# A change to a kernel

A Trainium2 kernel in raw Bass. Each change is traced through the code before it is run; then its result is given, and at the end why.

## The inputs

From the reference program:

~~~python
kernel_name = 'mk_adj_preln_d4_adj_512_2d96b9'
~~~

The reference program's inputs, by name, type and shape:

~~~text
x: float32 [3327, 512]
adj: int32 [3327, 3327]
L0_gnn_W_self: float32 [512, 512]
L0_gnn_b_self: float32 [512]
L0_gnn_W_nb: float32 [512, 512]
L0_gnn_b_nb: float32 [512]
L0_gnn_W_comb: float32 [1024, 512]
L0_gnn_b_comb: float32 [512]
L1_gnn_W: float32 [8, 512, 64]
L1_gnn_a: float32 [8, 128]
L2_gnn_W: float32 [4, 128, 128]
L2_gnn_a: float32 [4, 256]
L3_gnn_W: float32 [512, 512]
L3_gnn_a1: float32 [512]
L3_gnn_a2: float32 [512]
~~~

## The kernel

This version passes the check below. Parts that the changes do not touch are left out, as marked.

~~~python
import concourse.bass as bass
from concourse import mybir
from contextlib import ExitStack
N, D, P = 3327, 512, 128
NT = 26
LAST = N - (NT - 1) * P
NEG = -9000000000000000.0
HEADS = [1, 8, 4, 1]
FP32 = mybir.dt.float32
I32 = mybir.dt.int32
BF16 = mybir.dt.bfloat16
FP16 = mybir.dt.float16
# ... lines 13 to 16 left out
NK = 16
# ... lines 18 to 21 left out
HALF = 256
ROW = 2 * HALF + 8
# ... lines 24 to 34 stand in the diff
PAIRS = {1: 0, 2: 0, 3: 0, 4: 1, 5: 2, 6: 2, 7: 3, 8: 3, 14: 6}
def units(l, t):
# ... lines 37 to 49 stand in the diff
        self.nc, self.ctx, self.prefix = nc, ctx, prefix
    def __missing__(self, name):
# ... lines 52 to 59 left out
    def wait(self):
        if self.n:
            self.e.wait_ge(self.sem, self.n)
def rows(t):
    return min(P, N - t * P)
def pieces(t):
    return [(0, P)] if t < NT - 1 else [(0, 112), (112, LAST)]
# ... lines 67 to 73 stand in the diff
            for k in range(SLOTS[t]):
                before[l, s, k] = held[at]
                held[at] = (l, s, k)
                at += 1
    return base, before
def dense(nc, ctx, g, dr):
    f, WE, st, ident = g["f"], g["WE"], g["small"], g["ident"]
    S = Signals(nc, ctx, "n_")
    ps, ps2 = g["psum"][:, 0, :], g["psum"][:, 1, :]
    brow, ones = g["brow"], g["ones"]
    hT = f(0, 4 * N).rearrange("p (k n) -> p k n", n=N)
    WH = f(13312, NT * D).rearrange("p (t o) -> p t o", o=D)
    base = 13312 * 2
    DB, U = f(base, N), f(base + 3328, N)
    ADJ = f(base + 6656, N).bitcast(I32)
    V = f(base + 9984, N)
    PT = f(base + 13312, NT * P).rearrange("p (t i) -> p t i", i=P)
    WDB = f(base + 13312, 4 * P).rearrange("p (k i) -> p k i", i=P)
    assert base + 13312 + NT * P <= g["arena_words"]
    XT, YT, VT, H, HT, BI = (f(base + D * k, D) for k in range(6))
# ... lines 94 to 104 left out
    def sync(e):
        def at(i):
# ... lines 107 to 123 left out
        for l in range(4):
            NH, F = HEADS[l], D // HEADS[l]
# ... lines 126 to 162 left out
    def tensor(e):
        def product(w, n):
            for k in range(4):
                last = e.matmul(ps[:, 0:n], HT[:, k * P:(k + 1) * P], w(k), start=k == 0, stop=k == 3)
            return last
        for l in range(4):
            NH, F = HEADS[l], D // HEADS[l]
# ... lines 170 to 172 left out
            with e.Fori(0, NT):
                got(e, "tensor_turn")
                for k in range(4):
                    last = e.transpose(ps[:, k * P:(k + 1) * P], H[:, k * P:(k + 1) * P], ident)
# ... lines 177 to 184 left out
            for h in range(NH):
                if l:
                    for q, (j, n) in enumerate(columns):
                        got(e, "tensor_turn")
                        for k in range(4):
                            last = e.matmul(ps[:, 0:n], WDB[:, k, :], hT[:, k, j:j + n], start=k == 0, stop=k == 3)
                        last.then_inc(S["vector_turn"], 1)
                with e.Fori(0, NT):
                    for c, js in groups:
                        got(e, "tensor_turn")
                        for j, n in js:
                            last = e.transpose(ps[0:n, (j - c) * P:(j - c + 1) * P], U[:, j * P:j * P + n], ident)
# ... lines 197 to 202 left out
    def vector(e):
# ... lines 204 to 221 left out
        for l in range(4):
            NH, F = HEADS[l], D // HEADS[l]
# ... lines 224 to 245 left out
            for h in range(NH):
                if l:
                    got(e, "vector_turn")
                    e.tensor_copy(WDB, WE[:, l - 1, :, h:h + 1].broadcast_to([P, 4, P])).then_inc(S["tensor_turn"], 1)
                    for q, (j, n) in enumerate(columns):
                        got(e, "vector_turn")
                        after = "tensor_turn" if q < len(columns) - 1 else "sync_turn"
                        e.tensor_copy(DB[:, j:j + n], ps[:, 0:n]).then_inc(S[after], 1)
                with e.Fori(0, NT):
# ... lines 255 to 270 left out
                    for c, js in groups:
                        got(e, "vector_turn")
                        full = [j for j, n in js if n == P]
                        last = e.tensor_copy(PT[:, c:c + len(full), :], ps[:, 0:len(full) * P].rearrange("p (t i) -> p t i", i=P))
                        for j, n in js[len(full):]:
                            last = e.tensor_copy(PT[0:n, j, :], ps[0:n, (j - c) * P:(j - c + 1) * P])
# ... lines 277 to 293 left out
    return dict(sync=sync, tensor=tensor, vector=vector, scalar=scalar)
def edges(nc, ctx, g, dr):
    f, psum = g["f"], g["psum"]
    ident, WE = g["ident"], g["WE"]
    S = Signals(nc, ctx, "s_")
    g["flag_set"] = S["flag"]
    at = [0]
# ... lines 301 to 307 left out
    X = take(NT * D, ("p (t o) -> p t o", dict(o=D)))
    WLF = [take(4 * WIDE) for _ in range(2)]
    W0 = [w[:, 0:4 * D].rearrange("p (k o) -> p k o", k=4) for w in WLF]
    WL = [w.rearrange("p (k a o) -> p k a o", k=4, a=2) for w in WLF]
# ... lines 312 to 314 left out
    IDX, IDP, NID = take(NT * NK, by_tile(NK), U32), take(NT * NK, by_tile(NK), U32), take(NT, None, U32)
# ... lines 316 to 319 left out
    COUNT, FOUND, DEG, RDEG, CAP = (take(NT) for _ in range(5))
    HS = take(4 * NT, ("p (k t) -> p k t", dict(k=4)))
    B3, ones16 = take(HALF, None, BF16), take(P // 2, None, BF16)
# ... lines 323 to 332 left out
    hsum, mrow, fl, LONE = take(4), take(ROW), take(5), take(NT - 1)
    small = [take(20) for _ in range(2)]
    HH = [take(D) for _ in range(2)]
    H, SQ = HH
    HT = [take(D, ("p (k i) -> p k i", dict(k=4))) for _ in range(2)]
    WO = [take(WIDE) for _ in range(2)]
    ring = at[0]
    GB = take(NS * WIDE, ("p (n o) -> p n o", dict(o=WIDE)))
    after = at[0]
    at[0] = ring
    S1, S2, PA, PB = (take(4 * D, ("p (k o) -> p k o", dict(k=4))) for _ in range(4))
    MARK += [take(NSEG * PART // 2, None, FP16) for _ in range(2)]
    RAW2 = take(D)
    ADJ = [take(NSEG * SEG)]
# ... lines 347 to 352 stand in the diff
    assert at[0] <= g["arena_words"], at[0]
    at[0] = after
    XV = [take(2 * D) for _ in range(NX)]
    E = [take(NK * 8) for _ in range(2)]
    most, rden = take(16), take(16)
    Y = [take(D) for _ in range(2)]
    assert at[0] <= g["arena_words"], at[0]
# ... lines 360 to 363 left out
    p_num = [psum[:, 2, :], psum[:, 3, :], psum[:, 0, :]]
    p_wh, p_sc = psum[:, 6:8, 0:HALF + 8], psum[:, 5, 0:16]
    first = [(1.7, ("turn", 0))] + [(3.5, ("mix", 0, k)) for k in range(4)] + [(3.5, ("bias", 0))]
# ... lines 367 to 369 left out
    total, spent = sum(w for w, _ in work), 0.0
    JOBS = [[] for _ in range(NT + 1)]
    for w, job in work:
        spent += w
        JOBS[next(t for t in range(NT + 1) if t == NT or spent <= total * (t + 1) / 26)].append(job)
    JOBS[18].append(("turn", 3))
# ... lines 376 to 378 left out
    BASE, BEFORE = places()
    SETS, SET_OF, at_set = {}, {}, 0
# ... lines 381 to 397 stand in the diff
        e.wait_ge(S[name + "_0"], 16 * n)
        if t == NT - 1:
            e.wait_ge(S[name + "_1"], 16)
    def start_pieces(e, name, t, dst, src):
# ... lines 402 to 418 stand in the diff
        else:
            e.wait_ge(S["y"], s + 1)
    def ht_of(m, t):
        return HT[m % 2] if m >= NT else X[:, t, :].rearrange("p (k i) -> p k i", k=4)
# ... lines 423 to 427 left out
    def wait_products(e, m):
        if m < NT:
            e.wait_ge(S["own_self"], m + 1)
        else:
# ... lines 432 to 438 stand in the diff
    def sync(e):
        def load_adj(t):
            if t >= 3:
                e.wait_ge(S["mark"], t - 2)
# ... lines 443 to 446 left out
        def load_x(k):
            a, b = GROUPS[k]
            b = min(b, NT - 1)
            e.dma_start(X[:, a:b, :], dr["x"][a * P:b * P, :].rearrange("(t p) o -> p t o", p=P)).then_inc(S[f"x{k}"], 16)
            if k == 2:
                e.wait_ge(S["setup"], SETUP["xpad"])
                t = NT - 1
                start_pieces(e, "xc", t, lambda a, b: X[a:b, t, :], lambda a, b: dr["x"][t * P + a:t * P + b, :])
        def wl(i):
# ... lines 456 to 459 left out
            for a in range(2):
                e.dma_start(WL[i][:, :, a, 0:HALF], src[:, :, a, :]).then_inc(S[f"wl{i}"], 16)
# ... lines 462 to 471 left out
        for l, p in enumerate((32, 64, 64, 96)):
            e.dma_start(dr["T"][l][N + 1:N + 2, :], mrow[p:p + 1, :]).then_inc(S["empty_row"], 16)
            if l:
                e.dma_start(dr["T"][l][N:N + 1, :], mrow[0:1, :]).then_inc(S["zero"], 16)
# ... lines 476 to 480 left out
        e.wait_ge(S["mark"], NT - 1)
        for n in range(6):
            l, s = divmod(n, 2)
            l, NH = l + 1, HEADS[l + 1]
            F = D // NH
# ... lines 486 to 489 left out
            e.dma_start(AB[n].rearrange("p (h o) -> p h o", h=NH), src.broadcast_to([P, NH, F])).then_inc(S["ab"], 16)
        for a, b in [(0, (NT - 1) * P)] + [((NT - 1) * P + a, (NT - 1) * P + b) for a, b in pieces(NT - 1)]:
            e.dma_start(dr["XV"][a:b, D:2 * D], dr["x"][a:b, :]).then_inc(S["x_kept"], 16)
# ... lines 493 to 500 left out
        for l in range(4):
            if l == 1:
                wait_products(e, 2 * NT - 1)
# ... lines 504 to 510 stand in the diff
                    e.dma_start(dr["T"][l + 1][t * P + a:t * P + b, :], buf[a:b, 0:ROW]).then_inc(S["stored_end" if q else f"stored{s % 2}"], 16)
            if l < 2:
                e.wait_ge(S["mrow"], l + 1)
                e.dma_start(dr["T"][l + 1][N:N + 1, :], mrow[0:1, :]).then_inc(S["mean_out"], 16)
            elif l == 2:
                e.wait_ge(S["hsum"], 3)
                e.dma_start(dr["T"][3][N, 0:D].rearrange("(k p) -> p k", p=P), hsum, allow_slow_non_contiguous=True).then_inc(S["mean_out"], 16)
                e.dma_start(dr["T"][3][N:N + 1, D:ROW], mrow[0:1, HALF:HALF + 8]).then_inc(S["mean_out"], 16)
# ... lines 519 to 522 left out
    def tensor(e):
# ... lines 524 to 529 left out
        def turn(which):
            src = PA
            e.wait_ge(S["w3" if which == 3 else f"pa{which}"], 16)
            e.wait_ge(S["setup"], SETUP["ident"])
# ... lines 534 to 542 left out
        def bias(which):
# ... lines 544 to 546 left out
            for c in range(4):
                last = e.matmul(p_bias[0:1, :], g["bcol"][:, c:c + 1], w[:, c, :], start=which == 0 and c == 0, stop=False)
            last.then_inc(S["bias_mm"], 1)
            if which:
                e.wait_ge(S["bcomb"], 16)
                e.wait_ge(S["setup"], SETUP["ones"])
                e.matmul(p_bias[0:1, :], g["ones"][0:1, 0:1], g["brow"][0:1, 1, :], start=False, stop=True).then_inc(S["bias_sum"], 1)
        def turn_rows(src, n, m):
# ... lines 555 to 559 left out
            for k in range(4):
                last = e.transpose(to[:, k * P:k * P + n], src[0:n, k * P:(k + 1) * P], ident[0:n, 0:n])
            last.then_inc(S["tr"], 1)
        def node_tr(t, m, src=None):
            e.wait_ge(S["h"], m + 1)
            turn_rows((HH[m % 2] if m < NT else H) if src is None else src, rows(t), m)
        def own(t, part):
# ... lines 567 to 575 left out
            for k in (2 * part, 2 * part + 1):
                last = e.matmul(p_own[t % 2][0:n, :], ht_of(t, t)[:, k, 0:n], W0[0][:, k, :], start=k == 0, stop=k == 3)
            if part:
                last.then_inc(S["own_nb"], 1)
# ... lines 580 to 586 stand in the diff
                e.wait_ge(S["b3"], 3 * 16)
                e.wait_ge(S["setup"], SETUP["ones16"])
# ... lines 589 to 595 left out
            e.matmul(p_own[s % 2][0:n, :], ones16[0:3, 0:n], B3[0:3, :], start=False, stop=True).then_inc(S["own_self"], 1)
# ... lines 597 to 605 left out
        for t in range(NT + 1):
            for job in JOBS[t]:
                do(job)
            if t == NT - 3:
                e.wait_ge(S["kinds"], 1)
                e.wait_ge(S["setup"], SETUP["ones"])
                e.wait_ge(S["bias_row"], 1)
                e.matmul(p_before, UPPER, KIND, start=True, stop=True)
                e.matmul(p_count, g["ones"], KIND, start=True, stop=True).then_inc(S["counts"], 1)
# ... lines 615 to 621 stand in the diff
                if s == 0:
                    e.wait_ge(S[f"wl{l}"], 32)
                    e.wait_ge(S["we"], 2)
# ... lines 625 to 628 left out
            for a in range(2):
                last = e.matmul(p_wh[0:n, a, :], ht[:, k, 0:n], WL[l][:, k, a, :], start=k == 0, stop=k == 3)
# ... lines 631 to 637 stand in the diff
                e.wait_ge(S["ht"], 4 * m + k + 1)
# ... lines 639 to 645 stand in the diff
                    e.wait_ge(S["own_row"], NT)
# ... lines 647 to 653 stand in the diff
            for a in range(2):
                for k in range(4):
# ... lines 656 to 675 stand in the diff
                    if l == 1 and k < 4 and 0 <= r - 4 < NT:
                        products(l, r - 4, k)
                if l == 2 and 0 <= r - 4 < NT:
# ... lines 679 to 687 stand in the diff
                e.wait_ge(S["w_end"], 16)
# ... lines 689 to 692 left out
            for k in range(4):
                last = e.matmul(p_num[s % 3][0:n, :], HT[m % 2][:, k, 0:n], W0[0][:, k, :], start=k == 0, stop=k == 3)
            last.then_inc(S["proj"], 1)
    def scalar(e):
# ... lines 697 to 709 left out
        def bias(which):
# ... lines 711 to 713 left out
        def node_h(to, t, m, scale, shift):
            n = rows(t)
            if m >= NT:
                e.wait_ge(S["tr"], m)
            elif m >= 2:
                e.wait_ge(S["tr"], m - 1)
            e.activation(to[0:n, 0:D], X[0:n, t, :], ACT.Relu, bias=shift[0:n, :], scale=scale[0:n, :]).then_inc(S["h"], 1)
# ... lines 721 to 723 left out
        def node_ht(t, m, summed=True):
            n = rows(t)
            ht, src = ht_of(m, t), p_rows[m % 2] if m < NT else p_t
            e.wait_ge(S["tr"], m + 1)
            if m >= NT + 2:
                e.wait_ge(S["proj"], m - 2 - NT + 1)
            if not summed:
                e.activation(ht[:, :, 0:n], src.rearrange("p (k i) -> p k i", k=4)[:, :, 0:n], ACT.Copy).then_inc(S["ht"], 4)
                return
            for k in range(4):
                e.activation(ht[:, k, 0:n], p_t[:, k * P:k * P + n], ACT.Copy, accum_out=HS[:, k, t:t + 1]).then_inc(S["ht"], 1)
        def own(t, part):
# ... lines 736 to 742 left out
            if part == 0:
                if t + 2 < NT:
                    node_ht(t + 2, t + 2, False)
# ... lines 746 to 751 left out
            e.activation(TO[t % 4][0:n, :], p_own[t % 2][0:n, :], ACT.Copy).then_inc(S["own_row"], 1)
# ... lines 753 to 759 stand in the diff
                wait_out(e, "tout", NT - 2 + s)
            else:
                wait_out(e, "vout", s - 2)
            e.activation(WO[s % 2][0:n, 0:D], p_own[s % 2][0:n, :], ACT.Copy).then_inc(S["v_row"], 1)
            e.wait_ge(S["v_row"], s + 1)
            start_pieces(e, f"vout{s % 2}", t, lambda a, b: dr["XV"][t * P + a:t * P + b, 0:D], lambda a, b: WO[s % 2][a:b, 0:D])
        def mark(t):
# ... lines 767 to 769 left out
            else:
                e.wait_ge(S["setup"], SETUP["mark"])
            e.activation(MARK[t % 3].rearrange("p (s n) -> p s n", s=NSEG)[:, :, 0:SEG], ADJ[t % 3].bitcast(I32).rearrange("p (s n) -> p s n", s=NSEG),
                         ACT.Sign, accum_out=COUNT[:, t:t + 1]).then_inc(S["mark"], 1)
        mark(0)
        mark(1)
        for t in range(NT + 1):
            if t + 2 < NT:
                mark(t + 2)
            for job in JOBS[t]:
                if job[0] == "turn":
                    turn(job[1])
                elif job[0] == "mix":
                    mix(job[1], job[2])
                elif job[0] == "bias":
                    bias(job[1])
                else:
                    own(job[1], job[2])
        def exp(l, s):
# ... lines 789 to 795 stand in the diff
            if s >= 2:
                wait_stored(e, l, s - 2)
            elif l:
                wait_stored(e, l - 1, NT - 2 + s)
# ... lines 800 to 813 stand in the diff
            e.activation(WO[s % 2][0:n, D:ROW], p_sc[0:n, 0:8], ACT.Copy).then_inc(S["scored_row"], 1)
        def new_h(l, s):
            m = (l + 1) * NT + s
# ... lines 817 to 827 stand in the diff
                e.wait_ge(S["x_new"], 2 * NT + s - 1)
            e.activation(Y[s % 2], p_num[s % 3], ACT.Relu, scale=-1.0).then_inc(S["below"], 1)
            e.wait_ge(S["below"], s + 1)
            e.activation(Y[s % 2], Y[s % 2], ACT.Exp, scale=-1.0).then_inc(S["elu"], 1)
        def mean_row(l):
# ... lines 833 to 837 left out
            for a in range(2):
                last = e.activation(mrow[0:1, a * (HALF + 8):a * (HALF + 8) + HALF], p_t[0:1, a * HALF:(a + 1) * HALF], ACT.Copy)
            last.then_inc(S["mrow"], 1)
        for s in range(NT):
            own_self(s)
        for l in range(2):
# ... lines 844 to 846 left out
            for a in range(2):
                last = e.activation(WL[l][:, :, a, HALF:HALF + 8], WE[:, l, :, 8 * a:8 * a + 8], ACT.Copy)
            last.then_inc(S["we"], 1)
        for r in range(1, NT + 4):
# ... lines 851 to 857 stand in the diff
        for l in (1, 2):
            for r in range(NT + 6):
# ... lines 860 to 863 left out
                if 0 <= r - 5 < NT:
                    if l == 1:
                        products_out(l, r - 5)
# ... lines 867 to 873 stand in the diff
                    new_h(l, r - 3)
            if l == 1:
                mean_row(1)
        for r in range(1, NT + 2):
# ... lines 878 to 884 stand in the diff
            setup.wait()
            setup(e.memset(to, value))
        def identity_in(to, op):
# ... lines 888 to 890 left out
            setup(e.affine_select(out=to, in_=to, compare_op=op, fill=fill, base=0, pattern=pattern, channel_multiplier=mult))
        def iota(to, pattern, base, mult):
            setup.wait()
            setup(e.iota(to, pattern=pattern, base=base, channel_multiplier=mult, allow_small_or_imprecise_dtypes=True))
        identity_in(ident, ALU.not_equal)
        memset(X[96:P, NT - 1, :], 0.0)
# ... lines 897 to 900 left out
        iota(START, [[SEG, NSEG]], 1, 0)
# ... lines 902 to 907 stand in the diff
        memset(mrow[64:65, HALF:HALF + 8], LOW)
        memset(mrow[96:97, D:ROW], LOW)
        memset(g["ones"], 1.0)
        memset(WE.rearrange("p l k h -> p (l k h)"), 0.0)
        memset(ones16, 1.0)
        iota(CLASS, [[-1, NCL]], NK, 0)
        memset(ONES, 1.0)
# ... lines 915 to 920 stand in the diff
        e.dma_start(S2, dr["W_comb"][0:D, :].rearrange("(k p) o -> p k o", p=P)).then_inc(S["pb1"], 16)
# ... lines 922 to 965 left out
        e.wait_ge(S["mark"], NT - 3)
# ... lines 967 to 970 left out
        for t in range(NT):
            e.wait_ge(S["searched"], t + 1)
# ... lines 973 to 987 stand in the diff
        for t in range(NT - 4, NT):
# ... lines 989 to 993 left out
        for r in range(NT):
            rows_of(0, r)
            for s in (s for s in range(NT) if XV_AFTER[s] == r):
                if s == 0:
                    for t in (NT - 2, NT - 1):
                        wait_out(e, "vout", t)
# ... lines 1000 to 1021 stand in the diff
        searched = Steps(e, S["searched"])
        def rsqrt(chain, y, var, hv, t, free, scale=1.0):
            chain.wait()
            chain(e.tensor_scalar(hv, var, -0.5 / 2.25 * scale, -0.5 / 2.25 * 1e-5, ALU.mult, ALU.add))
# ... lines 1026 to 1161 left out
        for l in (1, 2, 3):
# ... lines 1163 to 1166 left out
            NH = HEADS[l]
            for s in range(2):
# ... lines 1169 to 1173 left out
                e.tensor_reduce(WE[:, l - 1, :, 8 - 8 * s:8 - 8 * s + NH], PA.rearrange("p k (h o) -> p k h o", h=NH), AX.X,
                                ALU.add).then_inc(S["reduced"], 1)
# ... lines 1176 to 1183 left out
        e.scalar_tensor_tensor(IDX, lists, -1.0, EMPTY, ALU.add, ALU.add).then_inc(S["idx"], 1)
# ... lines 1185 to 1195 left out
        place(e.tensor_reduce(fl[:, 0:1], COUNT, AX.X, ALU.max))
        place(e.tensor_reduce(fl[:, 1:2], R[:, :, NK - 1], AX.X, ALU.max))
        place(e.tensor_reduce(fl[:, 2:3], CAP, AX.X, ALU.max))
        place(e.tensor_reduce(fl[:, 3:4], LONE, AX.X, ALU.max))
        place.wait()
        e.tensor_reduce(fl[:, 4:5], fl[:, 0:4], AX.X, ALU.max).then_inc(S["fl"], 1)
# ... lines 1202 to 1208 stand in the diff
                yield
                e.wait_ge(S["squared"], (l - 1) * NT + s + 1)
            else:
                ln(e.bn_stats(st[:, 0:6], x))
                yield
                ln.wait()
                ln(e.bn_aggr(st[:, 6:8], st[:, 0:6]))
# ... lines 1216 to 1218 left out
            e.scalar_tensor_tensor(st[:, 9:10], st[:, 6:7], 1.0 if l else -1.0, st[:, 8:9], ALU.mult, ALU.mult).then_inc(S["ln"], 1)
            yield
        def mean_h(l):
            e.wait_ge(S["ht"], 4 * (l + 2) * NT)
            if l:
                e.wait_ge(S["mean"], l)
            place(e.tensor_reduce(hsum, HS, AX.X, ALU.add))
# ... lines 1226 to 1232 stand in the diff
            yield
            own.wait()
            e.scalar_tensor_tensor(X[:, t, :], X[:, t, :], 0.0, xv[:, D:2 * D], ALU.max, ALU.add).then_inc(S["x_new"], 1)
            yield
        own = Steps(e, S["own_step"])
        for r in range(NT + 1):
            finished = [s for s in range(NT) if XV_AFTER[s] == r - 1]
            nrm = (step for s in finished for step in norm(0, s))
            for s in finished:
# ... lines 1242 to 1244 left out
                    go(nrm, 3)
# ... lines 1246 to 1252 stand in the diff
                e.wait_ge(S["own_self"], r + 1)
# ... lines 1254 to 1266 stand in the diff
        e.wait_ge(S["flag_mm"], 1)
# ... lines 1268 to 1277 stand in the diff
            at = HALF if l < 3 else D
            d = GB[:, BASE[l, s]:BASE[l, s] + c * n, at:at + NH].rearrange("p (c k) h -> p c k h", c=c)
            top = most[:, 0:c * NH].rearrange("p (c h) -> p c h", c=c)
            for q in range(c):
                wait_gather(e, l, s + q)
# ... lines 1283 to 1291 stand in the diff
            soft.wait()
            soft(e.tensor_reduce(top, u.rearrange("p c k h -> p c h k"), AX.X, ALU.max))
            yield
            soft.wait()
            e.tensor_tensor(u, u, top.unsqueeze(2).broadcast_to([P, c, n, NH]), ALU.subtract).then_inc(S["shifted"], 1)
            yield
        def normalized(l, s):
            j, i, c, n, NH, u = weights_of(l, s)
# ... lines 1300 to 1305 left out
            soft.wait()
            soft(e.reciprocal(rden[:, 0:c * NH], rden[:, 0:c * NH]))
            yield
            soft.wait()
            e.tensor_tensor(u, u, den.unsqueeze(2).broadcast_to([P, c, n, NH]), ALU.mult).then_inc(S["normalized"], 1)
            yield
        pair = Steps(e, S["pair_step"])
# ... lines 1313 to 1326 stand in the diff
                else:
                    pair(weighed(k))
                    yield
# ... lines 1330 to 1339 stand in the diff
            elif l == 2:
                e.wait_ge(S["centred"], NT - 1 + s)
            if l == 1:
                e.scalar_tensor_tensor(x, num, 1.0, x, ALU.mult, ALU.add, accum_out=total).then_inc(S["x_new"], 1)
# ... lines 1344 to 1348 left out
            soft.wait()
            e.wait_ge(S["elu"], s + 1)
            e.scalar_tensor_tensor(x, Y[s % 2], -1.0, x, ALU.add, ALU.add, accum_out=total).then_inc(S["x_new"], 1)
# ... lines 1352 to 1373 left out
        for r in range(NT + 4):
# ... lines 1375 to 1381 left out
            if 0 <= r - 1 < NT:
                s = r - 1
                j, i, _, n, NH, us = weights_of(3, s)
                u = us[:, i]
                y, base = Y[s % 2], BASE[3, s]
# ... lines 1387 to 1390 left out
                    e.wait_ge(S["x_new"], 3 * NT)
# ... lines 1392 to 1405 stand in the diff
    return dict(sync=sync, tensor=tensor, vector=vector, scalar=scalar, gpsimd=gpsimd)
# ... lines 1407 to 1409 left out
def program(nc, ins, out):
    dr = {k: ins[v] for k, v in _W.items()}
    dr.update(x=ins["x"], adj=ins["adj"], out=out)
    with ExitStack() as ctx:
# ... lines 1414 to 1427 left out
        arena = ctx.enter_context(nc.sbuf_tensor("arena", [P, words], FP32))
        misc = ctx.enter_context(nc.sbuf_tensor("misc", [P, 1536], FP32))
        flag = ctx.enter_context(nc.sbuf_tensor("flag", [P, 1], I32))
        psum = ctx.enter_context(nc.psum_tensor("psum", [P, 8, D], FP32))
        def f(o, n):
            return arena[:, o:o + n]
# ... lines 1434 to 1440 left out
        def both(name):
# ... lines 1442 to 1473 left out
~~~

## The check

Each version is built for the chip and then run in the instruction-level simulator with its race detector on. The run must end, and the outputs must be finite and agree with the reference within bounds. A version can fail by a data race, a semaphore race, a deadlock, NaN or inf, wrong values, a read of memory that it has not written, or a refusal by the build. The simulator fills memory that was never written with NaN and refuses most reads of bytes that still belong to an earlier tile.

## Change 1, to the kernel above

~~~diff
--- before.py
+++ after.py
@@ -24,11 +24,23 @@
 WIDE = 2 * HALF + 16
 LOW = -1e30
 GUESS = float(0x5F3759DF - (1 << 30) - (1 << 22))
-TILES_WITH = [26, 24, 20, 15, 10, 6, 4, 2, 1, 1, 1, 1, 1, 1]
+NODES_WITH = [3328, 3008, 2528, 1888, 1280, 768, 416, 192, 96, 64, 32, 32, 32, 32]
+TILES_WITH = [-(-n // P) for n in NODES_WITH]
 SLOTS = [sum(t < n for n in TILES_WITH) for t in range(NT)]
 TOTAL = sum(SLOTS)
-ORDER = [24, 22, 23, 20, 21, 18, 19, 16, 17, 15, 13, 14, 11, 12, 10, 8, 9, 6, 7, 4, 5, 0, 1, 2, 3, 25]
-FIRST = [sum(SLOTS[t] for t in ORDER[:s]) for s in range(NT + 1)]
+def filled(t, k):
+    return min(P, NODES_WITH[k] - t * P)
+def short(t):
+    spans = []
+    for a in range(0, P, 32):
+        n = sum(filled(t, k) > a for k in range(SLOTS[t]))
+        if a == 96 and spans and spans[-1] == (64, 96, n):
+            spans[-1] = (64, P, n)
+        elif n < SLOTS[t]:
+            spans.append((a, a + 32, n))
+    return spans
+ORDERS = [[24, 22, 23, 20, 21, 18, 19, 16, 17, 15, 13, 14, 11, 12, 10, 8, 9, 6, 7, 4, 5, 0, 1, 2, 3, 25]] * 4
+FIRST = [[sum(SLOTS[t] for t in order[:s]) for s in range(NT + 1)] for order in ORDERS]
 NS = 32
 FIRST_XV = 14
 NX = 5
@@ -37,13 +49,21 @@
     pairs = PAIRS[SLOTS[t]] if l == 1 else 0
     return [(2 * k, 2) for k in range(pairs)] + [(k, 1) for k in range(2 * pairs, SLOTS[t])]
 def units_ahead(l, s):
-    return sum(len(units(i, t)) for i in range(1, l + 1) for t in (ORDER if i < l else ORDER[:s]))
+    return sum(len(units(i, t)) for i in range(1, l + 1) for t in (ORDERS[i] if i < l else ORDERS[l][:s]))
 def halvings(n):
     steps = []
     while n > 1:
         steps.append((n, min(n // 2, 2)))
         n -= steps[-1][1]
     return steps
+def additions(t):
+    ops = []
+    for n, c in halvings(SLOTS[t]):
+        if filled(t, n - c) == filled(t, n - 1):
+            ops.append((n - 2 * c, n - c, c, filled(t, n - 1), n == 2))
+        else:
+            ops += [(n - 2 * c + i, n - c + i, 1, filled(t, n - c + i), n == 2) for i in range(c)]
+    return ops
 class Signals(dict):
     def __init__(self, nc, ctx, prefix):
         super().__init__()
@@ -67,7 +87,7 @@
 def places():
     base, before, held, at = {}, {}, [None] * NS, 0
     for l in range(4):
-        for s, t in enumerate(ORDER):
+        for s, t in enumerate(ORDERS[l]):
             if at + SLOTS[t] > NS:
                 at = 0
             base[l, s] = at
@@ -347,6 +367,7 @@
     TO = [WO[0][:, 0:D], WO[1][:, 0:D], take(D), take(D)]
     PARTS = [v[0:1, 0:HALF].bitcast(BF16) for v in (KIND, AHEAD, take(HALF))]
     assert at[0] <= after
+    REST = f(at[0], after - at[0])
     at[0] = after
     AB = [f(after + D * n, D) for n in range(6)]
     ADJ = [take(NSEG * SEG), take(NSEG * SEG), ADJ[0]]
@@ -381,17 +402,17 @@
     for l in (1, 2, 3):
         s = 0
         while s < NT:
-            t, n = ORDER[s], SLOTS[ORDER[s]]
-            c = 2 if ORDER[s + 1:s + 2] == [t + 1] and SLOTS[t + 1] == n and BASE[l, s + 1] == BASE[l, s] + n else 1
+            t, n = ORDERS[l][s], SLOTS[ORDERS[l][s]]
+            c = 2 if ORDERS[l][s + 1:s + 2] == [t + 1] and SLOTS[t + 1] == n and BASE[l, s + 1] == BASE[l, s] + n else 1
             for i in range(c):
                 SET_OF[l, s + i] = (at_set, i, c)
             SETS[at_set] = (l, s, c)
             at_set, s = at_set + 1, s + c
     XV_AFTER = [next(r for r in range(max(s, FIRST_XV), NT) if r == NT - 1
-                     or NT * (FIRST[r + 1] - FIRST[FIRST_XV]) >= (s - 2) * (TOTAL - FIRST[FIRST_XV])) for s in range(NT)]
-    STEP_OF_LAST = ORDER.index(NT - 1)
-    SETUP = dict(ident=2, xpad=3, mark=9, eight=10, start=11, id=13, upper=15, mrow=20, ones=21, we=22, ones16=23, classes=24, line=25,
-                 sm=26, cap=26 + len(set(SLOTS)))
+                     or NT * (FIRST[0][r + 1] - FIRST[0][FIRST_XV]) >= (s - 2) * (TOTAL - FIRST[0][FIRST_XV])) for s in range(NT)]
+    STEP_OF_LAST = [order.index(NT - 1) for order in ORDERS]
+    SETUP = dict(ident=2, xpad=3, mark=9, eight=10, start=11, id=13, upper=15, mrow=21, ones=22, we=23, ones16=24, classes=25, line=26,
+                 sm=27, cap=27 + len(set(SLOTS)) + sum(len(short(t)) for t in range(NT)))
     def bank(kind, which, k):
         return 4 * BANKS.index((kind, which)) + k
     def wait_pieces(e, name, t, n):
@@ -402,17 +423,17 @@
         for q, (a, b) in enumerate(pieces(t)):
             e.dma_start(dst(a, b), src(a, b)).then_inc(S[f"{name}_{q}"], 16)
     def wait_gather(e, l, s):
-        e.wait_ge(S[f"gather{s % 8}"], 16 * (l * sum(SLOTS[t] for t in ORDER[s % 8::8]) + sum(SLOTS[t] for t in ORDER[s % 8:s + 1:8])))
+        e.wait_ge(S[f"gather{s % 8}"], 16 * (sum(SLOTS[t] for i in range(l) for t in ORDERS[i][s % 8::8]) + sum(SLOTS[t] for t in ORDERS[l][s % 8:s + 1:8])))
     def wait_used(e, l, s, k):
-        n = FIRST[s] + k + 1
+        n = FIRST[l][s] + k + 1
         if l == 0:
             e.wait_ge(S["added"], adds_ahead(s + 1))
         elif l < 3:
-            e.wait_ge(S["summed"], units_ahead(l, s) + max(i for i, (first, _) in enumerate(units(l, ORDER[s])) if first <= k) + 1)
+            e.wait_ge(S["summed"], units_ahead(l, s) + max(i for i, (first, _) in enumerate(units(l, ORDERS[l][s])) if first <= k) + 1)
         else:
             e.wait_ge(S["blended"], n)
     def adds_ahead(s):
-        return sum(max(len(halvings(SLOTS[t])), 1) for t in ORDER[:s])
+        return sum(max(len(additions(t)), 1) + (SLOTS[t] > 1 and filled(t, 1) < P) for t in ORDERS[0][:s])
     def wait_num_read(e, l, s):
         if l < 3:
             e.wait_ge(S["x_new"], l * NT + s + 1)
@@ -432,7 +453,7 @@
             e.wait_ge(S["proj"], m - NT + 1)
     def wait_stored(e, l, s):
         e.wait_ge(S[f"stored{s % 2}"], 16 * (l * NT // 2 + s // 2 + 1))
-        if s == STEP_OF_LAST:
+        if s == STEP_OF_LAST[l]:
             e.wait_ge(S["stored_end"], 16 * (l + 1))
     def halves(v):
         return v.rearrange("p (a o) -> p a o", a=2)
@@ -504,7 +525,7 @@
                 e.wait_ge(S["mean"], 1)
                 e.wait_ge(S["pw4"], 16)
                 e.dma_start(WLF[0][:, 0:4 * D], dr["PW"][4]).then_inc(S["w_end"], 16)
-            for s, t in enumerate(ORDER if l < 3 else []):
+            for s, t in enumerate(ORDERS[l] if l < 3 else []):
                 buf = WO[s % 2]
                 e.wait_ge(S["row" if l < 2 else "scored_row"], l * NT + s + 1)
                 for q, (a, b) in enumerate(pieces(t)):
@@ -580,7 +601,7 @@
             elif t + 2 < NT:
                 node_tr(t + 2, t + 2)
         def own_self(s):
-            t = ORDER[s]
+            t = ORDERS[0][s]
             n = rows(t)
             if s == 0:
                 e.wait_ge(S["bank_out"], bank("mix", 1, 3) + 1)
@@ -615,7 +636,7 @@
         for s in range(NT):
             own_self(s)
         def products(l, s, k):
-            t, m = ORDER[s], (l + 1) * NT + s
+            t, m = ORDERS[l][s], (l + 1) * NT + s
             n, ht = rows(t), HT[m % 2]
             e.wait_ge(S["ht"], 4 * m + k + 1)
             if k == 0:
@@ -631,7 +652,7 @@
             if k == 3:
                 last.then_inc(S["proj"], 1)
         def scores_of(s):
-            t, m = ORDER[s], 3 * NT + s
+            t, m = ORDERS[2][s], 3 * NT + s
             n = rows(t)
             e.wait_ge(S["scored_row"], m - NT)
             for k in range(4):
@@ -639,7 +660,7 @@
                 last = e.matmul(p_sc[0:n, :], HT[m % 2][:, k, 0:n], WE[:, 2, k, :], start=k == 0, stop=k == 3)
             last.then_inc(S["proj"], 1)
         def sums(l, s, n):
-            i, of = l * NT + s, units(l, ORDER[s])
+            i, of = l * NT + s, units(l, ORDERS[l][s])
             if n == 0:
                 if l == 1 and s < 3:
                     e.wait_ge(S["v_row"], NT)
@@ -647,7 +668,8 @@
                 else:
                     wait_num_read(e, *(divmod(i - 3, NT) if s >= 3 else (l - 1, NT - 1)))
             e.wait_ge(S["weighed"], units_ahead(l, s) + n + 1)
-            e.matmul(p_num[s % 3].rearrange("p (a o) -> p a o", a=2), ident, halves(GB[:, BASE[l, s] + of[n][0], :])[:, :, 0:HALF],
+            m = filled(ORDERS[l][s], of[n][0])
+            e.matmul(p_num[s % 3].rearrange("p (a o) -> p a o", a=2), ident[0:m, :], halves(GB[0:m, BASE[l, s] + of[n][0], :])[:, :, 0:HALF],
                      start=n == 0, stop=n == len(of) - 1).then_inc(S["summed"], 1)
         def mean(l):
             e.wait_ge(S["hsum"], l + 1)
@@ -656,20 +678,20 @@
                     last = e.matmul(p_t[0:1, a * HALF:(a + 1) * HALF], hsum[:, k:k + 1], WL[l][:, k, a, 0:HALF], start=k == 0, stop=k == 3)
             last.then_inc(S["mean"], 1)
             e.wait_ge(S["mrow"], l + 1)
-        node_tr(ORDER[0], NT)
+        node_tr(ORDERS[0][0], NT)
         for s in range(NT):
             for k in range(4):
                 products(0, s, k)
                 if s + 1 < NT and k == (1 if s == NT - 2 else 3):
-                    node_tr(ORDER[s + 1], NT + s + 1)
+                    node_tr(ORDERS[0][s + 1], NT + s + 1)
         e.wait_ge(S["fl"], 1)
         e.matmul(p_small[:, 0:1], g["ones"], fl[:, 4:5], start=True, stop=True).then_inc(S["flag_mm"], 1)
         mean(0)
         for l in (1, 2):
             for r in range(1, NT + 4):
                 if 0 <= r - 4 < NT:
-                    node_tr(ORDER[r - 4], (l + 1) * NT + r - 4, None if l == 1 else WO[(r - 4) % 2])
-                n = len(units(l, ORDER[r - 1])) if r - 1 < NT else 0
+                    node_tr(ORDERS[l][r - 4], (l + 1) * NT + r - 4, None if l == 1 else WO[(r - 4) % 2])
+                n = len(units(l, ORDERS[l][r - 1])) if r - 1 < NT else 0
                 for k in range(max(n, 4)):
                     if k < n:
                         sums(l, r - 1, k)
@@ -679,9 +701,9 @@
                     scores_of(r - 4)
             if l == 1:
                 mean(1)
-        for s, t in enumerate(ORDER):
+        for s, t in enumerate(ORDERS[3]):
             m, n = 4 * NT + s, rows(t)
-            e.wait_ge(S["blended"], FIRST[s + 1])
+            e.wait_ge(S["blended"], FIRST[3][s + 1])
             turn_rows(Y[s % 2], n, m)
             e.wait_ge(S["ht"], 4 * (m + 1))
             if s == 0:
@@ -753,7 +775,7 @@
             e.wait_ge(S["own_row"], t + 1)
             start_pieces(e, f"tout{t % 4}", t, lambda a, b: dr["T"][0][t * P + a:t * P + b, 0:D], lambda a, b: TO[t % 4][a:b, :])
         def own_self(s):
-            t = ORDER[s]
+            t = ORDERS[0][s]
             n = rows(t)
             e.wait_ge(S["own_self"], s + 1)
             if s < 2:
@@ -789,7 +811,7 @@
             j, i, c = SET_OF[l, s]
             if i:
                 return
-            w = c * SLOTS[ORDER[s]] * HEADS[l]
+            w = c * SLOTS[ORDERS[l][s]] * HEADS[l]
             e.wait_ge(S["shifted"], j + 1)
             e.activation(E[j % 2][:, 0:w], E[j % 2][:, 0:w], ACT.Exp).then_inc(S["exp"], 1)
         def wait_row_free(l, s):
@@ -800,14 +822,14 @@
             else:
                 wait_out(e, "vout", NT - 2 + s)
         def products_out(l, s):
-            t = ORDER[s]
+            t = ORDERS[l][s]
             n, buf = rows(t), WO[s % 2]
             wait_products(e, (l + 1) * NT + s)
             wait_row_free(l, s)
             e.activation(halves(buf)[0:n, :, :], p_wh[0:n, :, :], ACT.Copy).then_inc(S["row"], 1)
             e.activation(SM[0:n, (l + 1) % 2, t, :], p_wh[0:n, 1, HALF:HALF + 8], ACT.Copy).then_inc(S["scored_row"], 1)
         def scores_out(s):
-            t = ORDER[s]
+            t = ORDERS[2][s]
             n = rows(t)
             wait_products(e, 3 * NT + s)
             e.activation(SM[0:n, 1, t, :], p_sc[0:n, 8:16], ACT.Copy)
@@ -817,11 +839,11 @@
             e.wait_ge(S["ln"], l * NT + s + 1)
             if l == 2:
                 wait_row_free(l, s)
-            node_h(WO[s % 2] if l == 2 else H, ORDER[s], m, small[m % 2][:, 8:9], small[m % 2][:, 9:10])
+            node_h(WO[s % 2] if l == 2 else H, ORDERS[l][s], m, small[m % 2][:, 8:9], small[m % 2][:, 9:10])
         def squares(l, s):
             m = (l + 1) * NT + s
             e.wait_ge(S["centred"], (l - 1) * NT + s + 1)
-            e.activation(SQ, X[:, ORDER[s], :], ACT.Square, bias=small[m % 2][:, 6:7], accum_out=small[m % 2][:, 7:8]).then_inc(S["squared"], 1)
+            e.activation(SQ, X[:, ORDERS[l][s], :], ACT.Square, bias=small[m % 2][:, 6:7], accum_out=small[m % 2][:, 7:8]).then_inc(S["squared"], 1)
         def elu(s):
             e.wait_ge(S["summed"], units_ahead(2, s + 1))
             if s >= 2:
@@ -851,7 +873,7 @@
             if 0 <= r - 3 < NT:
                 products_out(0, r - 3)
             if 0 <= r - 2 < NT:
-                node_ht(ORDER[r - 2], NT + r - 2)
+                node_ht(ORDERS[0][r - 2], NT + r - 2)
             if r - 1 < NT:
                 new_h(0, r - 1)
         mean_row(0)
@@ -867,7 +889,7 @@
                     else:
                         scores_out(r - 5)
                 if 0 <= r - 4 < NT:
-                    node_ht(ORDER[r - 4], (l + 1) * NT + r - 4)
+                    node_ht(ORDERS[l][r - 4], (l + 1) * NT + r - 4)
                 if r < NT:
                     exp(l, r)
                 if 0 <= r - 3 < NT:
@@ -878,7 +900,7 @@
             if r - 1 < NT:
                 exp(3, r - 1)
             if 0 <= r - 2 < NT:
-                node_ht(ORDER[r - 2], 4 * NT + r - 2, False)
+                node_ht(ORDERS[3][r - 2], 4 * NT + r - 2, False)
     def gpsimd(e):
         setup = Steps(e, S["setup"])
         def memset(to, value):
@@ -902,6 +924,7 @@
         memset(R.rearrange("p t c -> p (t c)"), 0.0)
         iota(R[:, :, 17], [[P, NT]], 0, 1)
         identity_in(UPPER, ALU.is_gt)
+        memset(REST, 0.0)
         memset(mrow, 0.0)
         memset(mrow[0:1, D:ROW], float(N))
         memset(mrow[32:33, D:ROW], float(N + 1))
@@ -915,6 +938,9 @@
         memset(SM.rearrange("p a t h -> p (a t h)"), 0.0)
         for n in sorted(set(SLOTS), reverse=True):
             memset(CAP[:, SLOTS.index(n):], float(n))
+        for t in range(NT):
+            for a, b, n in short(t):
+                memset(CAP[a:b, t:t + 1], float(n))
         assert setup.n == SETUP["cap"]
         e.wait_ge(S["bank_in"], bank("turn", 0, 3) + 1)
         e.dma_start(PA, dr["W_self"].rearrange("(k p) o -> p k o", p=P)).then_inc(S["pa1"], 16)
@@ -973,15 +999,16 @@
             e.indirect_dma_start(dr["LIST"], bass.IndirectOffsetOnAxis(ap=ADDR[:, t:t + 1], axis=0), R[:, t, :], None,
                                  bounds_check=NT * P - 1, oob_is_err=False).then_inc(S["listed"], 16)
         def rows_of(l, s):
-            t = ORDER[s]
+            t = ORDERS[l][s]
             if s >= 8:
-                wait_used(e, l, s - 8, SLOTS[ORDER[s - 8]] - 1)
+                wait_used(e, l, s - 8, SLOTS[ORDERS[l][s - 8]] - 1)
             for k in range(SLOTS[t]):
                 old = BEFORE[l, s, k]
                 if old is not None:
                     wait_used(e, *old)
-                e.indirect_dma_start(GB[:, BASE[l, s] + k, 0:ROW], None, dr["T"][l],
-                                     bass.IndirectOffsetOnAxis(ap=(IDP if l else IDX)[:, t, k:k + 1], axis=0)).then_inc(S[f"gather{s % 8}"], 16)
+                n = filled(t, k)
+                e.indirect_dma_start(GB[0:n, BASE[l, s] + k, 0:ROW], None, dr["T"][l],
+                                     bass.IndirectOffsetOnAxis(ap=(IDP if l else IDX)[0:n, t, k:k + 1], axis=0)).then_inc(S[f"gather{s % 8}"], 16)
         e.wait_ge(S["scan"], NT)
         e.wait_ge(S["reduced"], 6)
         e.wait_ge(S["pw4"], 16)
@@ -1000,22 +1027,22 @@
                     e.wait_ge(S["x_kept"], 3 * 16)
                 if s >= NX:
                     e.wait_ge(S["x_new"], s - NX + 1)
-                e.indirect_dma_start(XV[s % NX], None, dr["XV"], bass.IndirectOffsetOnAxis(ap=NID[:, ORDER[s]:ORDER[s] + 1], axis=0),
+                e.indirect_dma_start(XV[s % NX], None, dr["XV"], bass.IndirectOffsetOnAxis(ap=NID[:, ORDERS[0][s]:ORDERS[0][s] + 1], axis=0),
                                      bounds_check=N - 1, oob_is_err=False).then_inc(S[f"xv{s % NX}"], 16)
         for l in (1, 2, 3):
-            for s in (NT - 2, NT - 1, STEP_OF_LAST):
+            for s in (NT - 2, NT - 1, STEP_OF_LAST[l - 1]):
                 wait_stored(e, l - 1, s)
             if l == 1:
                 e.wait_ge(S["moved"], NT)
             lag = 8 if l == 3 else 0
             for s in range(NT + lag):
-                if ORDER[s:s + 1] == [NT - 1]:
+                if ORDERS[l][s:s + 1] == [NT - 1]:
                     e.wait_ge(S["mean_out"], 16 * (l if l < 3 else 4))
                 if s < NT:
                     rows_of(l, s)
                 if l == 3 and s >= lag:
                     e.wait_ge(S["y"], s - lag + 1)
-                    t = ORDER[s - lag]
+                    t = ORDERS[3][s - lag]
                     e.indirect_dma_start(dr["out"], bass.IndirectOffsetOnAxis(ap=NID[:, t:t + 1], axis=0), X[:, t, :], None,
                                          bounds_check=N - 1, oob_is_err=False).then_inc(S["out"], 16)
     def vector(e):
@@ -1202,7 +1229,7 @@
         ln, added, soft, blend = (Steps(e, S[n]) for n in ("ln_step", "added", "soft_step", "blended"))
         def norm(l, s):
             m = (l + 1) * NT + s
-            st, x = small[m % 2], X[:, ORDER[s], :]
+            st, x = small[m % 2], X[:, ORDERS[l][s], :]
             e.wait_ge(S["x_new"], l * NT + s + 1)
             if l:
                 e.tensor_scalar(st[:, 6:7], st[:, 0:1], -1.0 / D, None, ALU.mult).then_inc(S["centred"], 1)
@@ -1226,7 +1253,7 @@
             place.wait()
             e.tensor_scalar(hsum, hsum, 1.0 / N, None, ALU.mult).then_inc(S["hsum"], 1)
         def own_added(s):
-            t, xv = ORDER[s], XV[s % NX]
+            t, xv = ORDERS[0][s], XV[s % NX]
             e.wait_ge(S[f"xv{s % NX}"], 16 * (s // NX + 1))
             e.wait_ge(S["added"], adds_ahead(s + 1))
             own(e.scalar_tensor_tensor(X[:, t, :], X[:, t, :], RDEG[:, t:t + 1], xv[:, 0:D], ALU.mult, ALU.add))
@@ -1246,7 +1273,7 @@
                 go(fin)
             go(nrm)
             if r < NT:
-                t, base = ORDER[r], BASE[0, r]
+                t, base = ORDERS[0][r], BASE[0, r]
                 wait_gather(e, 0, r)
                 e.tensor_copy(IDP[:, t, 0:SLOTS[t]], GB[:, base:base + SLOTS[t], D]).then_inc(S["moved"], 1)
                 go(nrm)
@@ -1254,13 +1281,15 @@
                 if SLOTS[t] == 1:
                     added(e.tensor_copy(X[:, t, :], GB[:, base, 0:D]))
                 made = [0] * SLOTS[t]
-                for n, c in halvings(SLOTS[t]):
-                    ready = max(made[n - 2 * c:n])
+                for i, j, c, m, last in additions(t):
+                    ready = max(made[i:i + c] + made[j:j + c])
                     if ready:
                         e.wait_ge(S["added"], ready)
-                    into, rest = GB[:, base + n - 2 * c:base + n - c, 0:D], GB[:, base + n - c:base + n, 0:D]
-                    added(e.tensor_tensor(X[:, t:t + 1, :] if n == 2 else into, into, rest, ALU.add))
-                    made[n - 2 * c:n - c] = [added.n] * c
+                    into, rest = GB[0:m, base + i:base + i + c, 0:D], GB[0:m, base + j:base + j + c, 0:D]
+                    added(e.tensor_tensor(X[0:m, t:t + 1, :] if last else into, into, rest, ALU.add))
+                    made[i:i + c] = [added.n] * c
+                    if last and m < P:
+                        added(e.tensor_copy(X[m:P, t, :], GB[m:P, base, 0:D]))
                     go(nrm, 3 * len(finished))
             go(nrm, 36)
         mean_h(0)
@@ -1268,10 +1297,10 @@
         e.tensor_scalar(g["flag"], p_small[:, 0:1], 0.5, None, ALU.is_gt).then_inc(S["flag"], 1)
         def weights_of(l, s):
             j, i, c = SET_OF[l, s]
-            n, NH = SLOTS[ORDER[s]], HEADS[l]
+            n, NH = SLOTS[ORDERS[l][s]], HEADS[l]
             return j, i, c, n, NH, E[j % 2][:, 0:c * n * NH].rearrange("p (c k h) -> p c k h", c=c, h=NH)
         def shifted(l, s):
-            t = ORDER[s]
+            t = ORDERS[l][s]
             j, i, c, n, NH, u = weights_of(l, s)
             if i:
                 return
@@ -1283,9 +1312,14 @@
             if s == 0:
                 e.wait_ge(S["scored_row"], l * NT)
             if l == 3 and SETS[j - 2][0] == 3:
-                e.wait_ge(S["blended"], FIRST[SETS[j - 2][1] + SETS[j - 2][2]])
+                e.wait_ge(S["blended"], FIRST[3][SETS[j - 2][1] + SETS[j - 2][2]])
             soft(e.tensor_tensor(u, d, SM[:, l % 2, t:t + c, 0:NH].unsqueeze(2).broadcast_to([P, c, n, NH]), ALU.add))
             yield
+            if any(short(t + q) for q in range(c)):
+                soft.wait()
+            for q in range(c):
+                for a, b, k in short(t + q):
+                    soft(e.memset(u[a:b, q, k:n, :], LOW))
             soft.wait()
             soft(e.scalar_tensor_tensor(u, u, 0.2, u, ALU.mult, ALU.max))
             yield
@@ -1313,14 +1347,15 @@
         def weigh(l, s):
             j, i, _, n, NH, us = weights_of(l, s)
             u = us[:, i]
-            def row(k):
-                return halves(GB[:, BASE[l, s] + k, :])[:, :, 0:HALF]
+            def row(k, m):
+                return halves(GB[0:m, BASE[l, s] + k, :])[:, :, 0:HALF]
             def weighed(k):
-                both = row(k).rearrange("p a (h o) -> p a h o", o=D // NH)
-                p = u[:, k, :].rearrange("p (a h) -> p a h", a=2).unsqueeze(3).broadcast_to([P, 2, NH // 2, D // NH])
+                m = filled(ORDERS[l][s], k)
+                both = row(k, m).rearrange("p a (h o) -> p a h o", o=D // NH)
+                p = u[0:m, k, :].rearrange("p (a h) -> p a h", a=2).unsqueeze(3).broadcast_to([m, 2, NH // 2, D // NH])
                 e.wait_ge(S["normalized"], j + 1)
                 return e.tensor_tensor(both, both, p, ALU.mult)
-            for k, size in units(l, ORDER[s]):
+            for k, size in units(l, ORDERS[l][s]):
                 if size == 1:
                     weighed(k).then_inc(S["weighed"], 1)
                     yield
@@ -1330,10 +1365,11 @@
                     pair(weighed(k + 1))
                     yield
                     pair.wait()
-                    e.tensor_tensor(row(k), row(k), row(k + 1), ALU.add).then_inc(S["weighed"], 1)
+                    m = filled(ORDERS[l][s], k + 1)
+                    e.tensor_tensor(row(k, m), row(k, m), row(k + 1, m), ALU.add).then_inc(S["weighed"], 1)
                     yield
         def finish(l, s):
-            x, num, total = X[:, ORDER[s], :], p_num[s % 3], small[((l + 1) * NT + s) % 2][:, 0:1]
+            x, num, total = X[:, ORDERS[l][s], :], p_num[s % 3], small[((l + 1) * NT + s) % 2][:, 0:1]
             e.wait_ge(S["summed"], units_ahead(l, s + 1))
             if s >= 2:
                 e.wait_ge(S["centred"], (l - 1) * NT + s - 1)
@@ -1392,14 +1428,15 @@
                 for k in range(n):
                     if k:
                         blend.wait()
-                        blend(e.scalar_tensor_tensor(y, GB[:, base + k, 0:D], u[:, k, :], y, ALU.mult, ALU.add))
+                        m = filled(ORDERS[3][s], k)
+                        blend(e.scalar_tensor_tensor(y[0:m], GB[0:m, base + k, 0:D], u[0:m, k, :], y[0:m], ALU.mult, ALU.add))
                     else:
                         blend(e.tensor_scalar(y, GB[:, base, 0:D], u[:, 0, :], None, ALU.mult))
                     go(sh)
             if 0 <= r - 3 < NT:
                 s = r - 3
-                n = rows(ORDER[s])
-                x = X[0:n, ORDER[s], :]
+                n = rows(ORDERS[3][s])
+                x = X[0:n, ORDERS[3][s], :]
                 wait_products(e, 4 * NT + s)
                 e.tensor_tensor(x, x, p_num[s % 3][0:n, :], ALU.add).then_inc(S["y"], 1)
             go(sh, 5)
~~~

### Trace

1. The hunks.
- Header: `NODES_WITH`, derived `TILES_WITH`, `filled`, `short`, `ORDERS` (four times the old list), nested `FIRST`.
- `units_ahead`, `places`, the set table, `XV_AFTER`, `STEP_OF_LAST`, and the waits take per-layer orders. `additions` replaces `halvings` in layer 0.
- `REST` names the ring gap and is memset. `SETUP` counts shift. `CAP` gets per-span memsets.
- `rows_of` gathers only partitions 0:n.
- `sums` contracts over m partitions. `weighed`, the pair add and the blend work on 0:m. `shifted` memsets `u` to LOW. Tile 23 gets a copy into `X[m:P]`.

2. Slot counts. Dividing `NODES_WITH` by 128 and rounding up: 26, 24 (23.5), 20 (19.75), 15 (14.75), 10, 6, 4 (3.25), 2, then 1 six times. This is the old `TILES_WITH`, so SLOTS are 14, 8, 7, 7, 6, 6, 5x4, 4x5, 3x5, 2x4, 1, 1 and bases are unchanged. Partial fills are: tile 23 k1 = 64; tile 19 k2 = 96; tile 14 k3 = 96; tile 3 k6 = 32; tile 1 k7 = 64; tile 0 k8 = 96, k9 = 64, k10 to k13 = 32.

3. Spans from `short`. Tile 0: (32,64,10), (64,96,9), (96,128,8). Tile 1: (64,128,7). Tile 3: (32,64,6), (64,128,6). Tile 14: (96,128,3). Tile 19: (96,128,2). Tile 23: (64,128,1). That is nine. Each starts on a quadrant, and the span starting at 32 is 32 partitions wide, so neither the CAP memsets nor the vector memsets cross awkwardly.

4. Does the setup count match? UPPER ends at 15, REST is 16, the five mrow memsets are 17 to 21, then ones 22, WE 23, ones16 24, CLASS 25, line 26, SM 27. There are 9 distinct SLOTS and 9 spans: 45, equal to `SETUP["cap"]`. The assert holds. `memset` begins with `setup.wait()`, so the CAP rewrite follows the wide CAP memset.

5. Layer 0 additions by hand.
- Tile 0: halvings (14,2) gives rest 12,13 with m=32; (12,2) gives rest 10,11 with m=32; (10,2) has rest 8,9 with 96 and 64, split into (6,8,96) and (7,9,64); later ops are full; last is (0,1,128).
- Tile 1: (4,6,128), (5,7,64). Tile 3: (3,5,128), (4,6,32).
- Tile 14: (0,2,128), (1,3,96). Tile 19: (1,2,96), then full.
- Tile 23: (0,1,64,last), then `X[64:128]` copied from slot base.
Every absent row is skipped only where it would have been an empty row. Does the counter agree? `adds_ahead` takes len(additions), at least 1, plus 1 only when SLOTS > 1 and filled(t,1) < P, which is tile 23 alone. It equals the increments. `made[i:i+c] + made[j:j+c]` covers both inputs of each add.

6. Which reads still span all 128 partitions? In layer 0 the copy into `IDP` reads `GB[:, base:base + SLOTS[t], D]`. The question is whether the ungathered partitions were ever written. Bases in layer 0: 24 at 0, 22 at 1, 23 at 3, 20 at 5, 21 at 7, 18 at 9, 19 at 12, 16 at 15, 17 at 18, 15 at 21, 13 at 24, 14 at 28. First-round partial slots are 4 (tile 23), 14 (tile 19) and 31 (tile 14).
- Slot 4, column 512 is ring word 2624, inside S2 (2048 to 4095), loaded over all partitions from `W_comb`.
- Slot 14 gives word 7904, inside PB (6144 to 8191); its writer is left out.
- Slot 31 gives word 16880 of 16896. The last aliased buffer is the `take(HALF)` of PARTS, used only on partition 0, so this word must lie in REST.

7. Does REST reach word 16880? Fixed takes are 8192 + 512 + 1024 + 256 = 9984. ADJ needs at least 3327 words and the two MARK buffers at least about that together, giving about 16640. NSEG, SEG and PART are left out; with small padding REST is about 250 words and covers 16880 to 16887. The existing assert bounds the sum at 16896, so only a 16-word window would miss. This stays slightly open.

8. Later stale reads. Round two (11, 12, 10, 8, 9, 6, 7) fills slots 0 to 31 with full tiles, before tiles 0, 1 and 3. So partial slots of tile 0 (20 to 25), tile 1 (7) and tile 3 (21) hold finite earlier gathers. By layer 1 the score columns at 256, even in slot 31 over the PARTS area, have been written everywhere.

9. Is a stale read ordered? Each gather waits on `wait_used` of the former occupant, and vector waits on that gather, so old writes precede the read through the Pool queue. Layer 3 column 512 may have been written by vector in layer 2's `weighed`; that passes through `weighed`, `summed`, the gather's wait and `wait_gather`. The Trainium skill's VectorE page says program order alone does not make a same-engine read safe; this semaphore chain supplies it. REST's memset is waited by the next setup step on Pool, before any gather.

10. Softmax. `soft.wait()` precedes the LOW memsets of `u`, and another `soft.wait()` follows them. The memsets are mutually disjoint. The stale sum is thus replaced; 0.2 times -1e30 is -2e29, the maximum comes from slot 0, and exp gives 0. All finite. Do the denominators lose anything? An absent neighbour contributed zero before, so no.

11. `sums`: the first unit has k=0 and m=128, so `start=True` writes all of the output. Later units use `ident[0:m, :]`, K=m, still 128 output partitions with zero added beyond m. For a pair, m is filled(k), and only 0:filled(k+1) is added into row k; row k beyond that remains its own weighted value. For tile 0, pair (8,9) adds over 64 and sums over 96. Both operands start at partition 0, and one bank holds 512 fp32 outputs.

12. Blend: k=0 writes all of y, later k update `y[0:m]` with scalar `u[0:m, k, :]` of shape [m,1]; the `blended` count is still one per slot, as `FIRST[3]` assumes. Gathers still add 16 each, and `wait_gather` sums identical counts. For tile 23, own_added waits on the extra copy before touching X.

13. Does the input fit the caps? CAP carries the same spans, and the maximum over CAP enters `fl`, so an overfull partition would raise the flag toward the dense path. The selecting lines are left out.

14. Leftover use of `ORDER` in an unprinted line would break the build; every printed one is converted, including STEP_OF_LAST and FIRST.

15. Weighing. The counts, splits and shapes agree. The riskiest new access is the whole-partition read of column D in slot 31 for tile 14, closed by `memset(REST, 0.0)`; next is slot 14 over PB. The forecast is a pass, with an unwritten read as the main residual risk.

Verdict before the run: it passes the check (chance of passing: 80 in 100).

### Result

The version passed the check. It also gave the right result on a Trainium2 chip.

## Why change 1 passed

A near version read memory that it had not written, or went out of bounds:

~~~text
RuntimeError: Attempt to read data for sbuf tensor arena (id: 6) accessed memory that's partially uninitialized
~~~

From that version to this one:

~~~diff
--- before.py
+++ after.py
@@ -368,4 +368,5 @@
     PARTS = [v[0:1, 0:HALF].bitcast(BF16) for v in (KIND, AHEAD, take(HALF))]
     assert at[0] <= after
+    REST = f(at[0], after - at[0])
     at[0] = after
     AB = [f(after + D * n, D) for n in range(6)]
@@ -411,6 +412,6 @@
                      or NT * (FIRST[0][r + 1] - FIRST[0][FIRST_XV]) >= (s - 2) * (TOTAL - FIRST[0][FIRST_XV])) for s in range(NT)]
     STEP_OF_LAST = [order.index(NT - 1) for order in ORDERS]
-    SETUP = dict(ident=2, xpad=3, mark=9, eight=10, start=11, id=13, upper=15, mrow=20, ones=21, we=22, ones16=23, classes=24, line=25,
-                 sm=26, cap=26 + len(set(SLOTS)) + sum(len(short(t)) for t in range(NT)))
+    SETUP = dict(ident=2, xpad=3, mark=9, eight=10, start=11, id=13, upper=15, mrow=21, ones=22, we=23, ones16=24, classes=25, line=26,
+                 sm=27, cap=27 + len(set(SLOTS)) + sum(len(short(t)) for t in range(NT)))
     def bank(kind, which, k):
         return 4 * BANKS.index((kind, which)) + k
@@ -924,4 +925,5 @@
         iota(R[:, :, 17], [[P, NT]], 0, 1)
         identity_in(UPPER, ALU.is_gt)
+        memset(REST, 0.0)
         memset(mrow, 0.0)
         memset(mrow[0:1, D:ROW], float(N))
~~~

The change gathers only `GB[0:n, BASE[l, s] + k, 0:ROW]`, yet layer 0 still reads all 128 partitions in `e.tensor_copy(IDP[:, t, 0:SLOTS[t]], GB[:, base:base + SLOTS[t], D])`. In the first trip round the ring the partial slots are 4 (tile 23), 14 (tile 19) and 31 (tile 14). For slot 31, partitions 96 to 127 receive nothing, and column D is ring word 31·528 + 512 = 16880 of 16896.

The aliased takes end before that word, or so it seems: NSEG, SEG and PART are not printed. `REST = f(at[0], after - at[0])` names the remainder and `memset(REST, 0.0)` fills it before any gather. `SETUP` moves up by one, which keeps `assert setup.n == SETUP["cap"]` true at 45.

The near version differs only in these lines and stopped with "memory that's partially uninitialized" in `arena`. The message names no instruction; the likely read is the `IDP` copy of slot 31. The rule comes from the check and the message: a `tensor_copy` like this one may not read unwritten bytes.

The value copied there is harmless, because the later gathers take their indices from `[0:n, t, k:k+1]` only. By layer 1 the full tiles of round two have written columns 0 to 519 of every slot.

The trace in hindsight. The forecast was right. Steps 6 and 7 decided it: they found the one read of never-gathered partitions and, for slot 31, closed it with the REST memset. Step 10 is false where it says "the maximum comes from slot 0": `tensor_reduce` takes the maximum over all k, and slot 0, gathered on every partition, only makes sure that a gathered score takes part in it. Step 6 left the writer of PB open, and step 7 rested on unprinted NSEG, SEG and PART; the pass settles that both words were written, and the near run fits the REST explanation. Steps 13 and 14 leaned on left-out lines; the pass settles step 14, and of step 13 only that the outputs are right for this input. The trace did not state why the stale `IDP` values do no harm.

To carry over. When gathers are narrowed to fewer partitions, list each later read that still spans all 128, and for the first use of each buffer slot find who wrote the remaining partitions, down to the gaps between aliased buffers.
